# A change to a kernel

A Trainium2 kernel in Tile for eight cores. Each change is traced through the code before it is run; then its result is given, and at the end why.

## The inputs

From the reference program:

~~~python
kernel_name = 'mk_xattn_ffn_d1_seqx_r4_693b3c'
~~~

The reference program's inputs, by name, type and shape, before any split over the cores:

~~~text
x: bfloat16 [8, 512, 256]
ctx_1024: bfloat16 [8, 512, 256]
L0_xattn_Wq: bfloat16 [256, 256]
L0_xattn_Wkv: bfloat16 [256, 512]
L0_xattn_Wout: bfloat16 [256, 256]
L0_xattn_bout: bfloat16 [256]
L0_ffn_q_node_w: bfloat16 [15, 256]
L0_ffn_q_node_b: bfloat16 [15]
L0_ffn_q_w1: bfloat16 [16, 256, 64]
L0_ffn_q_b1: bfloat16 [16, 64]
L0_ffn_q_w2: bfloat16 [16, 64, 256]
L0_ffn_q_b2: bfloat16 [16, 256]
L0_ffn_k_node_w: bfloat16 [15, 256]
L0_ffn_k_node_b: bfloat16 [15]
L0_ffn_k_w1: bfloat16 [16, 256, 64]
L0_ffn_k_b1: bfloat16 [16, 64]
L0_ffn_k_w2: bfloat16 [16, 64, 256]
L0_ffn_k_b2: bfloat16 [16, 256]
L0_ffn_v_node_w: bfloat16 [15, 256]
L0_ffn_v_node_b: bfloat16 [15]
L0_ffn_v_w1: bfloat16 [16, 256, 64]
L0_ffn_v_b1: bfloat16 [16, 64]
L0_ffn_v_w2: bfloat16 [16, 64, 256]
L0_ffn_v_b2: bfloat16 [16, 256]
~~~

## The kernel

This version passes the check below.

~~~python
import numpy as np
import ml_dtypes
from contextlib import ExitStack
from concourse import mybir
import concourse.bass as bass
F32 = mybir.dt.float32
BF = mybir.dt.bfloat16
FP = mybir.dt.float16
I32 = mybir.dt.int32
A = mybir.ActivationFunctionType
O = mybir.AluOpType
AX = mybir.AxisListType
PSUM = bass.MemoryType.PSUM
BIG = float(2.0 ** 100)
TREES = ("q", "k", "v")
ORDER = (1, 0, 2)
def input_shard_spec():
    m = ("core_a", "core_b", "hbm")
    return {"x": (m, None, None), "ctx_1024": (m, None, None)}
def _tree_tables():
    mask = np.zeros((48, 3, 8, 128), np.float32)
    sel = np.zeros((48, 48), np.float32)
    for leaf in range(16):
        cur, col = 0, np.zeros(16, np.float32)
        for lev in range(4):
            bit = (leaf >> (3 - lev)) & 1
            col[cur] = 1.0 if bit else -1.0
            col[15] -= 1.0 if bit else 0.0
            cur = 2 * cur + 1 + bit
        for t in range(3):
            c, half = leaf // 2, leaf % 2
            mask[t * 16:t * 16 + 16, t, c, half * 64:half * 64 + 64] = BIG * col[:, None]
            col3 = col.copy()
            col3[15] += 1.0
            sel[t * 16:t * 16 + 16, t * 16 + leaf] = col3
    return mask.reshape(48, -1), sel
def kernel(tc, ins, outs):
    nc = tc.nc
    bf = ml_dtypes.bfloat16
    mask_np, sel_np = _tree_tables()
    idn = np.zeros((128, 129), np.float32)
    idn[:, 0:128] = np.eye(128)
    idn[:, 128] = -1.0 * (np.arange(128) // 16 % 2 == 1)
    mask_d = nc.inline_tensor(mask_np.astype(bf), name="masktab")
    sel_d = nc.inline_tensor(sel_np.astype(bf), name="seltab")
    idn_d = nc.inline_tensor(idn, name="idn")
    idb_d = nc.inline_tensor(np.eye(128, dtype=bf), name="idb")
    idf_d = nc.inline_tensor(np.eye(128, dtype=np.float16), name="idf")
    with ExitStack() as es:
        es.enter_context(tc.manual_schedule())
        W = es.enter_context(tc.tile_pool(name="w", bufs=1))
        D = es.enter_context(tc.tile_pool(name="d", bufs=1))
        T = es.enter_context(tc.tile_pool(name="t", bufs=2))
        PP = es.enter_context(tc.tile_pool(name="pp", bufs=4))
        psO = es.enter_context(tc.tile_pool(name="psO", bufs=1, space=PSUM))
        psM = es.enter_context(tc.tile_pool(name="psM", bufs=3, space=PSUM))
        psSx = ExitStack()
        psS = psSx.enter_context(tc.tile_pool(name="psS", bufs=1, space=PSUM))
        x = D.tile([128, 4, 256], BF, name="x")
        ctx = D.tile([128, 4, 256], BF, name="ctx")
        idb = W.tile([128, 128], BF, name="idb")
        idf = W.tile([128, 128], FP, name="idf")
        ident = W.tile([128, 129], F32, name="ident")
        wq = W.tile([128, 2, 256], BF, name="wq")
        wkv = W.tile([128, 2, 512], BF, name="wkv")
        wo = W.tile([128, 2, 256], BF, name="wo")
        bo = W.tile([128, 256], BF, name="bo")
        nwt = W.tile([48, 256], BF, name="nwt")
        nb = W.tile([48, 1], BF, name="nb")
        b1r = W.tile([24, 128], BF, name="b1r")
        b2 = W.tile([128, 3, 256], BF, name="b2")
        w1s = W.tile([128, 3, 16, 2, 64], BF, name="w1s")
        w1 = W.tile([128, 3, 2, 16, 64], BF, name="w1")
        w2 = W.tile([128, 3, 8, 256], BF, name="w2")
        mask = W.tile([128, 3, 8, 128], BF, name="mask")
        selw = W.tile([128, 48], BF, name="selw")
        wqd = W.tile([128, 2, 16, 2, 16], BF, name="wqd")
        wkd = W.tile([128, 2, 16, 2, 16], BF, name="wkd")
        V = D.tile([128, 8, 16, 17], FP, name="V")
        gT = D.tile([128, 4, 128], FP, name="gT")
        selT = D.tile([128, 4, 128], FP, name="selT")
        warm = W.tile([128, 512], BF, name="warm")
        epsc = W.tile([128, 1], F32, name="epsc")
        mhalf = W.tile([128, 1], F32, name="mhalf")
        nc.gpsimd.memset(warm[:], 0.0)
        nc.gpsimd.memset(nwt[:], 0.0)
        nc.gpsimd.memset(nb[:], 1.0)
        xr = ins["x"][0].rearrange("(t p) d -> p t d", p=128)
        nc.sync.dma_start(out=x[:, 0], in_=xr[:, 0])
        nc.scalar.dma_start(out=idb[:], in_=idb_d[:, :])
        nc.sync.dma_start(out=ctx[:], in_=ins["ctx_1024"][0].rearrange("(t p) d -> p t d", p=128))
        nc.scalar.dma_start(out=ident[:], in_=idn_d[:, :])
        nc.sync.dma_start(out=wkv[:], in_=ins["L0_xattn_Wkv"][:, :].rearrange("(p k) n -> p k n", k=2))
        nc.sync.dma_start(out=wq[:], in_=ins["L0_xattn_Wq"][:, :].rearrange("(p k) n -> p k n", k=2))
        nc.sync.dma_start(out=x[:, 1:4], in_=xr[:, 1:4])
        nc.sync.dma_start(out=wo[:], in_=ins["L0_xattn_Wout"][:, :].rearrange("(p k) n -> p k n", k=2))
        nc.sync.dma_start(out=bo[:], in_=ins["L0_xattn_bout"][:].rearrange("(a n) -> a n", a=1).to_broadcast([128, 256]))
        nc.vector.memset(epsc[:], 1e-5)
        nc.vector.memset(mhalf[:], -0.5)
        nc.scalar.preload_act_table_set("natural_log_exp_and_others")
        nc.gpsimd.memset(V[:, :, :, 16:17], 1.0)
        nc.gpsimd.memset(b2[:].bitcast(I32), 0.0)
        nc.gpsimd.memset(selw[:].bitcast(I32), 0.0)
        nc.vector.memset(gT[:].bitcast(I32), 0.0)
        nc.vector.memset(selT[:].bitcast(I32), 0.0)
        nc.gpsimd.memset(mask[:].bitcast(I32), 0.0)
        for t, n in enumerate(TREES):
            nc.sync.dma_start(out=nwt[t * 16:t * 16 + 15, :], in_=ins[f"L0_ffn_{n}_node_w"][:, :])
            nc.sync.dma_start(out=b1r[t * 8:t * 8 + 8, :], in_=ins[f"L0_ffn_{n}_b1"][:, :].rearrange("(c l) h -> c (l h)", l=2))
            with nc.allow_non_contiguous_dma(reason="small bias vectors"):
                nc.sync.dma_start(out=nb[t * 16:t * 16 + 15, :], in_=ins[f"L0_ffn_{n}_node_b"][:].rearrange("(n a) -> n a", a=1))
            nc.sync.dma_start(out=b2[t * 16:t * 16 + 16, t, :], in_=ins[f"L0_ffn_{n}_b2"][:, :])
        nc.sync.dma_start(out=selw[0:48, :], in_=sel_d[:, :])
        nc.sync.dma_start(out=mask[0:48], in_=mask_d[:, :].rearrange("p (t c j) -> p t c j", t=3, c=8))
        for t in ORDER:
            n = TREES[t]
            nc.sync.dma_start(out=w1s[:, t], in_=ins[f"L0_ffn_{n}_w1"][:, :, :].rearrange("l (p k) h -> p l k h", k=2))
            nc.sync.dma_start(out=w2[:, t], in_=ins[f"L0_ffn_{n}_w2"][:, :, :].rearrange("(c l) h o -> (l h) c o", l=2))
        nc.sync.dma_start(out=idf[:], in_=idf_d[:, :])
        pw = psO.tile([128, 512], F32, name="po")
        for i in range(5):
            nc.tensor.matmul(pw[:], warm[:, 0:128], warm[:], start=True, stop=True)
        xnT = D.tile([128, 2, 512], FP, name="xnT")
        xnL = D.tile([128, 2, 512], FP, name="xnL")
        ctxT = D.tile([128, 2, 512], BF, name="ctxT")
        qx = D.tile([128, 4, 512], FP, name="qx")
        kT = D.tile([128, 4, 1024], FP, name="kT")
        nwT = W.tile([128, 2, 48], BF, name="nwT")
        st = D.tile([128, 4, 6], F32, name="st")
        mv = D.tile([128, 4, 2], F32, name="mv")
        lv = D.tile([128, 4], F32, name="lv")
        rs = D.tile([128, 4], F32, name="rs")
        xf = D.tile([128, 4, 256], F32, name="xf")
        xb = D.tile([128, 4, 256], F32, name="xb")
        b1f = W.tile([128, 24], F32, name="b1f")
        nbneg = W.tile([48, 1], F32, name="nbneg")
        wk4 = wkv[:, :, 0:256].rearrange("p k (h d) -> p k h d", h=16)
        wq4 = wq[:].rearrange("p k (h d) -> p k h d", h=16)
        wkg = [[wkd[:, k, 4 * g:4 * g + 4].rearrange("p h u d -> p (h u d)") for k in range(2)] for g in range(4)]
        wqg = [[wqd[:, k, 4 * g:4 * g + 4].rearrange("p h u d -> p (h u d)") for k in range(2)] for g in range(4)]
        def x_norm(ts):
            for t in ts:
                nc.vector.bn_stats(st[:, t, :], x[:, t, :])
            for t in ts:
                nc.vector.bn_aggr(mv[:, t, :], st[:, t, :])
            c = slice(ts[0], ts[-1] + 1)
            nc.scalar.activation(lv[:, c], mv[:, c, 1], A.Ln, bias=epsc[:])
            nc.scalar.activation(rs[:, c], lv[:, c], A.Exp, scale=-0.5)
        def x_scale(ts):
            for t in ts:
                nc.vector.tensor_scalar(xf[:, t, :], x[:, t, :], mv[:, t, 0:1], rs[:, t:t + 1], op0=O.subtract, op1=O.mult)
        def copy(eng, out, in_):
            if eng == "act":
                nc.scalar.copy(out, in_)
            else:
                nc.vector.tensor_copy(out, in_)
        def ctx_t(t):
            pt = psM.tile([128, 2, 128], BF, name="pm")
            for k in range(2):
                nc.tensor.transpose(pt[:, k, :], ctx[:, t, k::2], idb[:])
            nc.scalar.copy(ctxT[:, :, t * 128:t * 128 + 128], pt[:])
        def ctx_k(g, eng):
            pk = psM.tile([128, 512], F32, name="pm")
            for k in range(2):
                nc.tensor.matmul(pk[:], wkg[g][k], ctxT[:, k, :], start=(k == 0), stop=(k == 1))
            copy(eng, kT[:, g, 0:512], pk[:])
        def proj_v(kb, eng):
            src = ctxT if kb < 4 else xnT
            c0 = (kb % 4) * 128
            ps = psM.tile([128, 256], F32, name="pm")
            for k in range(2):
                nc.tensor.matmul(ps[:], src[:, k, c0:c0 + 128], wkv[:, k, 256:512], start=(k == 0), stop=(k == 1))
            copy(eng, V[:, kb, :, 0:16], ps[:].rearrange("p (h d) -> p h d", h=16))
        def xprep(t, eng):
            c = slice(t * 128, t * 128 + 128)
            pt = psM.tile([128, 2, 128], F32, name="pm")
            for k in range(2):
                nc.tensor.transpose(pt[:, k, :], xf[:, t, k::2], ident[:, 0:128])
            copy(eng, xnT[:, :, c], pt[:])
            nc.vector.tensor_tensor(xnL[:, :, c], pt[:], xnT[:, :, c], op=O.subtract)
            yield
            for g2 in range(0, 4, 2):
                ps = psM.tile([128, 2, 128], F32, name="pm")
                for g in range(2):
                    for i, (k, src) in enumerate(((0, xnT), (1, xnT), (0, xnL), (1, xnL))):
                        nc.tensor.matmul(ps[:, g, :], wqg[g2 + g][k], src[:, k, c], start=(i == 0), stop=(i == 3))
                qh = T.tile([128, 2, 128], FP, name="qh")
                copy(eng, qh[:], ps[:])
                nc.vector.scalar_tensor_tensor(qx[:, g2:g2 + 2, c], qh[:], ident[:, 128:129], ps[:], op0=O.mult, op1=O.add)
                yield
            pk = psM.tile([128, 4, 128], F32, name="pm")
            for g in range(4):
                for k in range(2):
                    nc.tensor.matmul(pk[:, g, :], wkg[g][k], xnT[:, k, c], start=(k == 0), stop=(k == 1))
            nc.vector.tensor_copy(kT[:, :, 512 + t * 128:640 + t * 128], pk[:])
            yield
            proj_v(4 + t, "dve")
            yield
        def small_weights():
            ptn = psM.tile([128, 2, 48], BF, name="pm")
            for k in range(2):
                nc.tensor.transpose(ptn[:, k, :], nwt[:, k::2], idb[0:48, 0:48])
            nc.vector.tensor_copy(nwT[:], ptn[:])
            ptb = psM.tile([128, 24], BF, name="pm")
            nc.tensor.transpose(ptb[:], b1r[:], idb[0:24, 0:24])
            nc.vector.tensor_copy(b1f[:], ptb[:])
            nc.vector.tensor_scalar(nbneg[:], nb[:], -1.0, None, op0=O.mult)
            yield
        x_norm([0])
        x_scale([0])
        for u in range(2):
            for k in range(2):
                nc.vector.tensor_copy(wkd[:, k, :, u, :], wk4[:, k])
        for u in range(2):
            for k in range(2):
                nc.vector.tensor_copy(wqd[:, k, :, u, :], wq4[:, k])
        for t in range(4):
            ctx_t(t)
        xp0 = xprep(0, "act")
        next(xp0)
        ctx_k(0, "act")
        next(xp0)
        next(xp0)
        x_norm([1, 2, 3])
        for t in range(4):
            nc.gpsimd.tensor_add(xb[:, t], x[:, t], bo[:])
        x1 = D.tile([128, 4, 256], F32, name="x1")
        q2T = D.tile([128, 2, 512], FP, name="q2T")
        k2T = D.tile([128, 2, 512], FP, name="k2T")
        v2 = D.tile([128, 4, 256], FP, name="v2")
        class Fill:
            pass
        def s_fill(t, units):
            f = Fill()
            f.units = units
            s = psS.tile([128, 4, 4, 128], F32, name="s")
            for u, (g, kb) in enumerate(units):
                for j in range(4):
                    r = 32 * j
                    nc.tensor.matmul(s[:, j, u, :], kT[r:r + 32, g, kb * 128:kb * 128 + 128],
                                     qx[r:r + 32, g, t * 128:t * 128 + 128], start=True, stop=True,
                                     skip_group_check=True)
            f.P = PP.tile([128, 4, 4, 128], FP, name="P")
            nc.scalar.activation(f.P[:], s[:], A.Exp, scale=0.25)
            if units[0][1] == 4 + t:
                for j in range(4):
                    nc.gpsimd.affine_select(f.P[:, j], f.P[:, j], pattern=[[0, 4], [1, 128]],
                                            compare_op=O.is_ge, fill=0.0, base=0, channel_multiplier=-1)
            return f
        def av(po, f, first):
            for u, (g, kb) in enumerate(f.units):
                for j in range(4):
                    h = 4 * g + j
                    nc.tensor.matmul(po[:, h, :], f.P[:, j, u, :], V[:, kb, h, :], start=(first and u + j == 0), stop=True,
                                     skip_group_check=True)
        stream = []
        for t in range(4):
            if t == 0:
                fills = [[(g, kb) for kb in range(4)] for g in range(4)]
                fills.insert(2, [(g, 4) for g in range(4)])
            else:
                fills = [[(g, kb) for g in range(4)] for kb in range(4 + t)]
                fills.insert(len(fills) - 2, [(g, 4 + t) for g in range(4)])
            for i, units in enumerate(fills):
                stream.append((t, units, i == len(fills) - 3, i == len(fills) - 1))
        xTs = {}
        tail = [False]
        def chain(t, po, nap=0):
            rd = T.tile([128, 16], F32, name="rd")
            nc.vector.reciprocal(rd[:], po[:, :, 16])
            o = T.tile([128, 16, 16], F32, name="o")
            nc.vector.tensor_tensor(o[:], po[:, :, 0:16], rd[:].unsqueeze(2).to_broadcast([128, 16, 16]), op=O.mult)
            yield
            pt = psM.tile([128, 2, 128], F32, name="pm")
            of = o[:].rearrange("p h d -> p (h d)")
            for k in range(2):
                nc.tensor.transpose(pt[:, k, :], of[:, k::2], ident[:, 0:128])
            oT = T.tile([128, 2, 2, 128], FP, name="oT")
            nc.vector.tensor_copy(oT[:, 0], pt[:])
            nc.vector.tensor_tensor(oT[:, 1], pt[:], oT[:, 0], op=O.subtract)
            yield
            ps = psM.tile([128, 256], F32, name="pm")
            for i in range(2):
                for k in range(2):
                    nc.tensor.matmul(ps[:], oT[:, i, k, :], wo[:, k, :], start=(i + k == 0), stop=(i + k == 2))
            nc.vector.tensor_tensor(x1[:, t, :], ps[:], xb[:, t, :], op=O.add)
            st2 = T.tile([128, 6], F32, name="st2")
            mv2 = T.tile([128, 2], F32, name="mv2")
            rs2 = T.tile([128, 1], F32, name="rs2")
            nc.vector.bn_stats(st2[:], x1[:, t, :])
            nc.vector.bn_aggr(mv2[:], st2[:])
            nc.vector.tensor_scalar(rs2[:], mv2[:, 1:2], 1e-5, None, op0=O.add)
            nc.gpsimd.tensor_tensor(rs2[:], rs2[:], mhalf[:, 0:1], op=O.pow)
            yield
            xn2 = T.tile([128, 256], F32, name="xn2")
            nc.vector.tensor_scalar(xn2[:], x1[:, t, :], mv2[:, 0:1], rs2[:], op0=O.subtract, op1=O.mult)
            yield
            pt = psM.tile([128, 2, 128], F32, name="pm")
            for k in range(2):
                nc.tensor.transpose(pt[:, k, :], xn2[:, k::2], ident[:, 0:128])
            xT = T.tile([128, 2, 2, 128], FP, name="xT")
            nc.vector.tensor_copy(xT[:, 0], pt[:])
            nc.vector.tensor_tensor(xT[:, 1], pt[:], xT[:, 0], op=O.subtract)
            xTs[t] = xT
            yield
            ps = psM.tile([48, 128], F32, name="pm")
            for i in range(2):
                for k in range(2):
                    nc.tensor.matmul(ps[:], nwT[:, k, :], xT[:, i, k, :], start=(i + k == 0), stop=(i + k == 2))
            nc.vector.tensor_scalar(gT[0:48, t, :], ps[:], nbneg[:], None, op0=O.is_ge)
            yield
            ps = psM.tile([48, 128], F32, name="pm")
            nc.tensor.matmul(ps[:], selw[:], gT[:, t, :], start=True, stop=True)
            nc.vector.tensor_scalar(selT[0:48, t, :], ps[:], 0.0, None, op0=O.max)
        def ffn(t, order):
            tok = slice(t * 128, t * 128 + 128)
            xT = xTs[t]
            hids = {}
            def l1(tr):
                hid = T.tile([128, 8, 128], FP, name="hid", bufs=3)
                hids[tr] = hid
                for g in range(2):
                    ph = psM.tile([128, 4, 128], F32, name="pm")
                    for i in range(4):
                        c = 4 * g + i
                        nc.tensor.matmul(ph[:, i, :], mask[:, tr, c, :], gT[:, t, :], start=True, stop=False)
                        for k in range(2):
                            nc.tensor.matmul(ph[:, i, :], w1[:, tr, k, 2 * c:2 * c + 2, :].rearrange("p l h -> p (l h)"),
                                             xT[:, 0, k, :], start=False, stop=(k == 1))
                        if i == 1:
                            yield
                    if tail[0] and g == 1:
                        for i in range(4):
                            c = 4 * g + i
                            nc.scalar.activation(hid[:, c, :], ph[:, i, :], A.Relu, bias=b1f[:, 8 * tr + c:8 * tr + c + 1])
                    else:
                        hb = T.tile([128, 4, 128], FP, name="hb")
                        nc.vector.scalar_tensor_tensor(hb[:], ph[:], -30000.0,
                                                       b1f[:, 8 * tr + 4 * g:8 * tr + 4 * g + 4].unsqueeze(2).to_broadcast([128, 4, 128]),
                                                       op0=O.max, op1=O.add)
                        nc.vector.tensor_scalar(hid[:, 4 * g:4 * g + 4, :], hb[:], 0.0, None, op0=O.max)
                    yield
            def l2(tr):
                hid = hids[tr]
                if tr < 2:
                    pq = psM.tile([128, 2, 128], F32, name="pm")
                    for oc in range(2):
                        nc.tensor.matmul(pq[:, oc, :], b2[:, tr, oc * 128:oc * 128 + 128], selT[:, t, :], start=True, stop=False)
                        for c in range(8):
                            nc.tensor.matmul(pq[:, oc, :], w2[:, tr, c, oc * 128:oc * 128 + 128], hid[:, c, :],
                                             start=False, stop=(c == 7))
                        if oc == 0:
                            yield
                    dst = q2T if tr == 0 else k2T
                    nc.vector.tensor_copy(dst[:, :, tok], pq[:])
                else:
                    pq = psM.tile([128, 256], F32, name="pm")
                    nc.tensor.matmul(pq[:], selT[:, t, :], b2[:, 2, :], start=True, stop=False)
                    for c in range(8):
                        nc.tensor.matmul(pq[:], hid[:, c, :], w2[:, 2, c, :], start=False, stop=(c == 7))
                        if c == 3:
                            yield
                    nc.vector.tensor_copy(v2[:, t, :], pq[:])
                yield
            a, b, c = order
            yield from l1(a)
            yield from l1(b)
            yield from l2(a)
            if t == 3:
                yield from l2(b)
                yield from l1(c)
            else:
                yield from l1(c)
                yield from l2(b)
            yield from l2(c)
        heavy = []
        chains = []
        def run(queue, n):
            while n > 0 and queue:
                if next(queue[0], "end") == "end":
                    queue.pop(0)
                else:
                    n -= 1
        def first_slot():
            ctx_k(1, "dve")
            yield
            next(xp0)
            yield
            ctx_k(2, "act")
            x_scale([1])
            yield
            proj_v(0, "dve")
            proj_v(1, "dve")
            yield
            proj_v(2, "dve")
            proj_v(3, "dve")
            yield
            ctx_k(3, "act")
            yield
            next(xp0)
            yield
            x_scale([2, 3])
        heavy.append(first_slot())
        heavy.append(xprep(1, "dve"))
        heavy.append(small_weights())
        heavy.append(xprep(2, "dve"))
        heavy.append(xprep(3, "dve"))
        held, ready, po = [], [], {}
        SLOT = [5, 4, 4, 4, 3] + [3] * 6 + [2, 2, 3, 2, 2, 3, 2] + [2, 3, 2, 2, 2, 3, 2, 2]
        def do_av(item):
            t, f, last = item
            first = t not in po
            if first:
                po[t] = psO.tile([128, 16, 17], F32, name="po")
            av(po[t], f, first)
            if last:
                chains.append(chained(t))
        def chained(t):
            yield from chain(t, po[t])
            heavy.append(ffn(t, ORDER))
        for i, (t, units, is_diag, is_last) in enumerate(stream):
            f = s_fill(t, units)
            run(chains, 1)
            for item in ready:
                do_av(item)
            if is_diag:
                held.append((t, f, False))
                ready = []
            elif held and not is_last:
                ready = [(t, f, False)]
                ready, nxt = [], [(t, f, False)]
                ready = nxt
            elif held:
                for item in held:
                    do_av(item)
                held = []
                ready = [(t, f, True)]
            else:
                ready = [(t, f, is_last)]
            if i in (1, 4, 7):
                tt = ORDER[i // 3]
                nc.gpsimd.tensor_copy(w1[:, tt].bitcast(I32).rearrange("p k l h -> p l k h"), w1s[:, tt].bitcast(I32))
            n = SLOT[i]
            run(heavy, n - 1)
            run(chains, 1)
            run(heavy, 1)
        for item in ready:
            do_av(item)
        psSx.close()
        psT = es.enter_context(tc.tile_pool(name="psT", bufs=4, space=PSUM))
        every = [D.tile([128, 8, 256], BF, name=f"every{t}") for t in range(4)]
        res = [D.tile([128, 256], BF, name=f"res{t}") for t in range(4)]
        mx = [D.tile([128, 2], F32, name=f"mx{t}") for t in range(4)]
        nm = [D.tile([128, 1], F32, name=f"nm{t}") for t in range(4)]
        sm = [D.tile([128, 1], F32, name=f"sm{t}") for t in range(4)]
        rc = [D.tile([128, 1], F32, name=f"rc{t}") for t in range(4)]
        p2 = [D.tile([128, 512], FP, name=f"p2{t}") for t in range(4)]
        pT = [D.tile([128, 4, 128], FP, name=f"pT{t}") for t in range(4)]
        s2, pa = [None] * 4, [None] * 4
        def scores2(t, c0, c1):
            if s2[t] is None:
                s2[t] = psT.tile([128, 512], F32, name="s2")
            for oc in range(2):
                nc.tensor.matmul(s2[t][:, c0:c1], q2T[:, oc, t * 128:t * 128 + 128], k2T[:, oc, c0:c1],
                                 start=(oc == 0), stop=(oc == 1))
            i = 0 if c0 == 0 else 1
            nc.vector.tensor_reduce(mx[t][:, i:i + 1], s2[t][:, c0:c1], axis=AX.X, op=O.max)
        def softmax2(t):
            if t < 3:
                nc.vector.tensor_scalar(nm[t][:], mx[t][:, 0:1], mx[t][:, 1:2], -1.0 / 16, op0=O.max, op1=O.mult)
            else:
                nc.vector.tensor_scalar(nm[t][:], mx[t][:, 0:1], -1.0 / 16, None, op0=O.mult)
            nc.scalar.activation(p2[t][:], s2[t][:], A.Exp, bias=nm[t][:], scale=1.0 / 16, accum_out=sm[t][:])
            nc.vector.reciprocal(rc[t][:], sm[t][:])
        def transpose2(t, eng):
            pt = psM.tile([128, 4, 128], FP, name="pm")
            for kb in range(4):
                nc.tensor.transpose(pt[:, kb, :], p2[t][:, kb * 128:kb * 128 + 128], idf[:])
            copy(eng, pT[t][:], pt[:])
        def av2(t, kbs):
            if pa[t] is None:
                pa[t] = psT.tile([128, 256], F32, name="s2")
            for kb in kbs:
                nc.tensor.matmul(pa[t][:], pT[t][:, kb, :], v2[:, kb, :], start=(kb == 0), stop=(kb == 3))
        tail[0] = True
        n_scores = 0
        while chains:
            run(chains, 1)
            if not chains:
                break
            run(heavy, 4)
            if not heavy:
                if n_scores < 3:
                    scores2(n_scores, 0, 384)
                    n_scores += 1
        last = heavy.pop()
        while heavy:
            run(heavy, 1)
        while n_scores < 3:
            scores2(n_scores, 0, 384)
            n_scores += 1
        steps = lambda n: [next(last) for _ in range(n)]
        steps(4)
        steps(4)
        steps(2)
        for t in range(3):
            scores2(t, 384, 512)
        softmax2(0)
        steps(2)
        scores2(3, 0, 512)
        softmax2(1)
        steps(2)
        softmax2(2)
        transpose2(0, "dve")
        steps(2)
        softmax2(3)
        transpose2(1, "act")
        av2(0, range(3))
        steps(1)
        transpose2(2, "dve")
        av2(1, range(3))
        steps(1)
        transpose2(3, "act")
        av2(2, range(3))
        av2(3, range(3))
        for t in range(4):
            av2(t, [3])
            nc.vector.scalar_tensor_tensor(res[t][:], pa[t][:], rc[t][:], x1[:, t, :], op0=O.mult, op1=O.add)
        with tc.collective(replica_groups=[list(range(8))], shared_outs=[e[:] for e in every], sems=4) as cc:
            for t in range(4):
                cc.remote_dma_broadcast_einops(every[t][:], res[t][:], remote_sem=cc.sems[t], repeat="R p f -> S p R f")
            for t in range(4):
                cc.wait_inc(cc.sems[t], 16, acquire=[every[t][:]])
        for t in range(4):
            eng = nc.sync if t % 2 == 0 else nc.scalar
            eng.dma_start(out=outs[0][:, t * 128:t * 128 + 128, :].rearrange("r p f -> p r f"), in_=every[t][:])
~~~

## The check

Each version is built for the chip and then run in the instruction-level simulator with its race detector on. The run must end, and the outputs must be finite and agree with the reference within bounds. A version can fail by a data race, a semaphore race, a deadlock, NaN or inf, wrong values, a read of memory that it has not written, or a refusal by the build. The simulator fills memory that was never written with NaN and refuses most reads of bytes that still belong to an earlier tile. Tile gives a tile its slot at its first write; tiles of one tag take their slots in the order in which the code first writes them, while other ready work may be reordered; a deadlock over slots is found when the kernel is built.

## Change 1, to the kernel above

~~~diff
--- before.py
+++ after.py
@@ -138,9 +138,9 @@
         wq4 = wq[:].rearrange("p k (h d) -> p k h d", h=16)
         wkg = [[wkd[:, k, 4 * g:4 * g + 4].rearrange("p h u d -> p (h u d)") for k in range(2)] for g in range(4)]
         wqg = [[wqd[:, k, 4 * g:4 * g + 4].rearrange("p h u d -> p (h u d)") for k in range(2)] for g in range(4)]
+        def x_stats(t):
+            nc.vector.bn_stats(st[:, t, :], x[:, t, :])
         def x_norm(ts):
-            for t in ts:
-                nc.vector.bn_stats(st[:, t, :], x[:, t, :])
             for t in ts:
                 nc.vector.bn_aggr(mv[:, t, :], st[:, t, :])
             c = slice(ts[0], ts[-1] + 1)
@@ -164,38 +164,37 @@
             for k in range(2):
                 nc.tensor.matmul(pk[:], wkg[g][k], ctxT[:, k, :], start=(k == 0), stop=(k == 1))
             copy(eng, kT[:, g, 0:512], pk[:])
-        def proj_v(kb, eng):
-            src = ctxT if kb < 4 else xnT
-            c0 = (kb % 4) * 128
-            ps = psM.tile([128, 256], F32, name="pm")
-            for k in range(2):
-                nc.tensor.matmul(ps[:], src[:, k, c0:c0 + 128], wkv[:, k, 256:512], start=(k == 0), stop=(k == 1))
-            copy(eng, V[:, kb, :, 0:16], ps[:].rearrange("p (h d) -> p h d", h=16))
-        def xprep(t, eng):
+        def proj_v(kbs, eng):
+            ps = psM.tile([128, len(kbs), 256], F32, name="pm")
+            for i, kb in enumerate(kbs):
+                src = ctxT if kb < 4 else xnT
+                c0 = (kb % 4) * 128
+                for k in range(2):
+                    nc.tensor.matmul(ps[:, i], src[:, k, c0:c0 + 128], wkv[:, k, 256:512], start=(k == 0), stop=(k == 1))
+            copy(eng, V[:, kbs[0]:kbs[-1] + 1, :, 0:16], ps[:].rearrange("p k (h d) -> p k h d", h=16))
+        def x_t(t, eng):
             c = slice(t * 128, t * 128 + 128)
             pt = psM.tile([128, 2, 128], F32, name="pm")
             for k in range(2):
                 nc.tensor.transpose(pt[:, k, :], xf[:, t, k::2], ident[:, 0:128])
             copy(eng, xnT[:, :, c], pt[:])
             nc.vector.tensor_tensor(xnL[:, :, c], pt[:], xnT[:, :, c], op=O.subtract)
-            yield
-            for g2 in range(0, 4, 2):
-                ps = psM.tile([128, 2, 128], F32, name="pm")
-                for g in range(2):
-                    for i, (k, src) in enumerate(((0, xnT), (1, xnT), (0, xnL), (1, xnL))):
-                        nc.tensor.matmul(ps[:, g, :], wqg[g2 + g][k], src[:, k, c], start=(i == 0), stop=(i == 3))
-                qh = T.tile([128, 2, 128], FP, name="qh")
-                copy(eng, qh[:], ps[:])
-                nc.vector.scalar_tensor_tensor(qx[:, g2:g2 + 2, c], qh[:], ident[:, 128:129], ps[:], op0=O.mult, op1=O.add)
-                yield
+        def proj_q(t, g0, ng, eng):
+            c = slice(t * 128, t * 128 + 128)
+            ps = psM.tile([128, ng, 128], F32, name="pm")
+            for g in range(ng):
+                for i, (k, src) in enumerate(((0, xnT), (1, xnT), (0, xnL), (1, xnL))):
+                    nc.tensor.matmul(ps[:, g, :], wqg[g0 + g][k], src[:, k, c], start=(i == 0), stop=(i == 3))
+            qh = T.tile([128, ng, 128], FP, name="qh")
+            copy(eng, qh[:], ps[:])
+            nc.vector.scalar_tensor_tensor(qx[:, g0:g0 + ng, c], qh[:], ident[:, 128:129], ps[:], op0=O.mult, op1=O.add)
+        def proj_k(t, eng):
+            c = slice(t * 128, t * 128 + 128)
             pk = psM.tile([128, 4, 128], F32, name="pm")
             for g in range(4):
                 for k in range(2):
                     nc.tensor.matmul(pk[:, g, :], wkg[g][k], xnT[:, k, c], start=(k == 0), stop=(k == 1))
-            nc.vector.tensor_copy(kT[:, :, 512 + t * 128:640 + t * 128], pk[:])
-            yield
-            proj_v(4 + t, "dve")
-            yield
+            copy(eng, kT[:, :, 512 + t * 128:640 + t * 128], pk[:])
         def small_weights():
             ptn = psM.tile([128, 2, 48], BF, name="pm")
             for k in range(2):
@@ -205,7 +204,7 @@
             nc.tensor.transpose(ptb[:], b1r[:], idb[0:24, 0:24])
             nc.vector.tensor_copy(b1f[:], ptb[:])
             nc.vector.tensor_scalar(nbneg[:], nb[:], -1.0, None, op0=O.mult)
-            yield
+        x_stats(0)
         x_norm([0])
         x_scale([0])
         for u in range(2):
@@ -216,11 +215,13 @@
                 nc.vector.tensor_copy(wqd[:, k, :, u, :], wq4[:, k])
         for t in range(4):
             ctx_t(t)
-        xp0 = xprep(0, "act")
-        next(xp0)
+        x_t(0, "act")
         ctx_k(0, "act")
-        next(xp0)
-        next(xp0)
+        x_stats(1)
+        x_stats(2)
+        proj_q(0, 0, 2, "act")
+        x_stats(3)
+        proj_q(0, 2, 2, "act")
         x_norm([1, 2, 3])
         for t in range(4):
             nc.gpsimd.tensor_add(xb[:, t], x[:, t], bo[:])
@@ -381,32 +382,51 @@
                     queue.pop(0)
                 else:
                     n -= 1
-        def first_slot():
+        def early():
             ctx_k(1, "dve")
             yield
-            next(xp0)
+            proj_k(0, "dve")
+            x_scale([1])
             yield
             ctx_k(2, "act")
-            x_scale([1])
-            yield
-            proj_v(0, "dve")
-            proj_v(1, "dve")
-            yield
-            proj_v(2, "dve")
-            proj_v(3, "dve")
+            yield
+            proj_v([0, 1], "act")
+            yield
+            x_t(1, "dve")
+            yield
+            proj_v([2, 3], "act")
             yield
             ctx_k(3, "act")
             yield
-            next(xp0)
-            yield
+            proj_v([4], "dve")
             x_scale([2, 3])
-        heavy.append(first_slot())
-        heavy.append(xprep(1, "dve"))
-        heavy.append(small_weights())
-        heavy.append(xprep(2, "dve"))
-        heavy.append(xprep(3, "dve"))
+            yield
+            proj_q(1, 0, 2, "dve")
+            yield
+            proj_q(1, 2, 2, "dve")
+            yield
+            proj_k(1, "act")
+            yield
+            proj_v([5], "dve")
+            yield
+            x_t(2, "dve")
+            yield
+            small_weights()
+            yield
+            x_t(3, "dve")
+            yield
+            for t in (2, 3):
+                proj_q(t, 0, 2, "dve")
+                yield
+                proj_q(t, 2, 2, "dve")
+                yield
+                proj_k(t, "act")
+                yield
+                proj_v([4 + t], "dve")
+                yield
+        heavy.append(early())
         held, ready, po = [], [], {}
-        SLOT = [5, 4, 4, 4, 3] + [3] * 6 + [2, 2, 3, 2, 2, 3, 2] + [2, 3, 2, 2, 2, 3, 2, 2]
+        SLOT = [5, 3, 2, 3, 2] + [2, 2, 2, 2, 3, 3] + [2, 3, 2, 3, 2, 3, 2] + [2, 3, 2, 3, 2, 3, 2, 2]
         def do_av(item):
             t, f, last = item
             first = t not in po
~~~

### Trace

1. The diff, hunk by hunk.
 - `x_stats(t)` is split out of `x_norm`; it touches `st` and `x`.
 - `proj_v(kbs, eng)` takes a list. Its `pm` tile is `[128, len(kbs), 256]` F32, and one copy goes into `V[:, kbs[0]:kbs[-1] + 1, :, 0:16]`.
 - `xprep` is split into `x_t` (`xnT`, `xnL`), `proj_q` (`qh`, `qx`) and `proj_k` (`kT` from column 512).
 - `small_weights` loses its yield and becomes a plain call.
 - The prologue calls `x_stats(0..3)`, `x_t(0)`, `ctx_k(0)` and two `proj_q(0, ...)`.
 - One generator `early()` replaces `first_slot`, three `xprep` and `small_weights` on `heavy`.
 - `SLOT` has new counts.

2. Statistics. `x_norm([0])` follows `x_stats(0)`. `x_norm([1, 2, 3])` follows `x_stats(1)`, `x_stats(2)` and `x_stats(3)`. Each `bn_aggr` therefore reads a written `st[:, t, :]`. `x_scale([1])` and `x_scale([2, 3])` come later, inside `early`, after `rs` is written. This closes.

3. PSUM for the wider `proj_v`. Two blocks of 256 F32 make 2 * 256 * 4 = 2048 bytes, exactly one bank. Do the two `start` flags harm each other? For i=0 the k loop runs start then stop, and only then does i=1 start. The Trainium skill's PSUM page says that `first_mm` clears bits and not data, so block 0's finished sums stay. The banks are `psO` 1, `psM` 3 and `psS` 4, which makes 8, unchanged. `proj_q` with ng=2 keeps `[128, 2, 128]`, as before.

4. Operands of the new copies. `proj_v([0, 1], "act")` issues `nc.scalar.copy` from PSUM F32 into SBUF FP16; ScalarE reads PSUM and writes SBUF. The output `V[:, 0:2, :, 0:16]` and the input `p k h d` both have shape 128, 2, 16, 16. `proj_k(t, "act")` copies 128, 4, 128 on both sides. These are legal.

5. Numbering the units of `early`, one per yield:
 - 1 `ctx_k(1)`
 - 2 `proj_k(0)` and `x_scale([1])`
 - 3 `ctx_k(2)`
 - 4 `proj_v([0, 1])`
 - 5 `x_t(1)`
 - 6 `proj_v([2, 3])`
 - 7 `ctx_k(3)`
 - 8 `proj_v([4])` and `x_scale([2, 3])`
 - 9 and 10 `proj_q(1, ...)`
 - 11 `proj_k(1)`
 - 12 `proj_v([5])`
 - 13 `x_t(2)`
 - 14 `small_weights()`
 - 15 `x_t(3)`
 - 16 to 19 tile 2 (q, q, k, v)
 - 20 to 23 tile 3.

 `run(queue, n)` takes one off n per yield, so slot i runs exactly `SLOT[i]` units while the generator lasts. `SLOT` has 5+6+7+8 = 26 entries, and the stream has 5+6+7+8 = 26 fills.

6. Slots by hand. i=0 runs units 1-5; i=1 (3) runs 6-8; i=2 (2) runs 9-10; i=3 (3) runs 11-13; i=4 (2) runs 14-15; i=5 to i=8 (2 each) run 16-23.

7. Are `kT` and `qx` ready for each fill?
 - Fill 0 uses g=0, kb 0..3: `ctx_k(0)` and `proj_q(0, 0, 2)` are in the prologue.
 - Fill 1 uses g=1: unit 1, in slot 0.
 - Fill 2 is the diagonal kb=4: unit 2.
 - Fill 3 uses g=2: unit 3. Fill 4 uses g=3: unit 7, in slot 1.
 - Fill 5 opens t=1 and needs `qx` of tile 1: units 9 and 10, in slot 2.
 - Fill 8 is the diagonal kb=5: unit 11.
 - Fill 11 opens t=2: units 16 and 17, in slot 5. Its diagonal is at i=15, after unit 18.
 - t=3 opens at i=18, after unit 21.

 All are written first.

8. Is `V` ready for each `av`? At i=0 the last branch sets `ready = [(t, f, is_last)]` with fill 0, whose units are (0,0), (0,1), (0,2), (0,3). At i=1 the body runs in this order: `f = s_fill(t, units)`, `run(chains, 1)`, then `for item in ready: do_av(item)`, and only later `run(heavy, n - 1)`. So fill 0's `av` is issued with only slot 0's units 1-5 done.
 It reads `V[:, kb, h, :]`, 17 columns, for kb = 0, 1, 2, 3 and h = 0..3. Unit 4 wrote kb 0 and 1. Kb 2 and 3 are written by unit 6, which slot 1 runs after that `do_av`.

9. Does anything else write `V[:, 2:4, :, 0:16]` earlier? The only other writer of `V` is `nc.gpsimd.memset(V[:, :, :, 16:17], 1.0)`, which writes column 16 only. The prologue has no `proj_v` call. In the old version slot 0's five units were `ctx_k(1)`, `next(xp0)`, `ctx_k(2)`, `proj_v` 0 and 1, then `proj_v` 2 and 3, so the fifth unit filled these blocks; now `x_t(1)` takes that place.
 Could scheduling put unit 6 first? Dependencies are taken in program order, so the later copy into `V[:, 2:4]` is a write after that read and is held behind it. The matmuls for u=2 and u=3 read bytes that nothing has written, on every schedule.

10. What those bytes hold. `V` is a tile of pool `D` with bufs=1 and a tag of its own, so no earlier tile sits there; the memory is fresh and holds the simulator's NaN. Heads 0..3 of `po[0]` would turn NaN, then `o`, `x1[:, 0]` and `res[0]`. The NaN follows from the unwritten read.

11. Remaining `V` reads. Fill 1's `av` is at i=2, after unit 6. The held diagonal kb=4 is consumed at i=4, after unit 8. For t=1 the held kb=5 is used at i=10, after unit 12. Kb=6 and 7 are written in slots 6 and 8, well before use. Only fill 0 is early.

12. `small_weights` is unit 14, in slot 4. The chain of t=0 is appended at i=5, when its last `av` is issued, so `nwT` and `nbneg` precede the gate matmul, and `b1f` precedes the FFN. This closes.

13. Weighing. One fault stands, certain on every schedule: at i=1, `av` of fill 0 reads `V` blocks 2 and 3, columns 0..15, before `proj_v([2, 3], "act")` exists in program order. No race comes with it, since the tracked order is definite, only wrong. The forecast is a read of never-written memory, with NaN as its consequence.

Verdict before the run: it reads memory that it has not written, or goes out of bounds (chance of passing: 3 in 100).

### Result

The version read memory that it had not written, or went out of bounds.

~~~text
concourse.bass_interp.WorkerFailure: Worker process crashed during simulation: 1 (exit code 1), 2 (exit code 1), 3 (exit code 1), 4 (exit code 1), 5 (exit code 1), 6 (exit code 1), 7 (exit code 1), 8 (exit code 1)
Worker 1 raised RuntimeError: Attempt to read data for sbuf tensor V_137 (id: 26) accessed memory that's partially uninitialized
(The other workers' errors are in this exception's `raised`, and on stderr.)
~~~

## Trying a fix

Steps 8 and 9 found this fault. The message's sbuf tensor V_137 is tile `V`, and "partially uninitialized" fits them: of the 17 columns that such a matmul reads in blocks 2 and 3, column 16 is written, columns 0..15 are not. Exchanging units 5 and 6 puts `proj_v([2, 3], "act")` into slot 0, before fill 0's `av`.

~~~diff
--- before.py
+++ after.py
@@ -393,7 +393,7 @@
             proj_v([0, 1], "act")
             yield
+            proj_v([2, 3], "act")
+            yield
             x_t(1, "dve")
-            yield
-            proj_v([2, 3], "act")
             yield
             ctx_k(3, "act")
~~~

Slot 0 now ends with the projection of `V` blocks 2 and 3, so all four blocks precede the `av` at i=1. `x_t(1)` becomes unit 6 in slot 1, after `x_scale([1])` in unit 2 and before `proj_q(1, ...)` in units 9 and 10. The unit count stays 23 and no tile grows, so `SLOT`, banks and later chains keep their places. What remains is a second fault that the early stop hid; none shows in the recount. Chance of passing: 93 in 100.

The patched version passed the check.

The run confirms that the exchange cures the fault; the patched version was not run on a chip. The patch adds no wait of its own and drops none of the regrouping. It gives up only the place of `x_t(1, "dve")` in slot 0. The forecast's worry about a hidden second fault did not come true in this check. The recount shows no other `av` ahead of its `V` blocks, so no other place needs mending.

## Why change 1 failed

The deciding rule is that Tile's dependencies follow traced order: a write traced after a read cannot supply it, and is instead held behind it. Step 9 uses this rule. Before the change the write was traced first, so Tile made the `av` matmuls wait for it. The count gave that order: `SLOT[0]` was 5, and the fifth unit of `first_slot` ended with the projection of blocks 2 and 3.

A chip would be harmed too: those matmuls would take leftover SBUF bytes as values (not run).

The trace in hindsight. Step 8 decided it, by setting the five units of slot 0 against the four kb of fill 0 and the place of `do_av` before `run(heavy, n - 1)`. Step 9 holds as well: no other line writes those columns earlier.

The first result settles the unwritten read. The NaN chain of step 10 was never reached, since the simulator stopped at the read. The patched version's pass bears out the wider `proj_v` tile, the ScalarE copies and the order of the later slots.

To carry over. When units in a generator are regrouped and a slot count decides how many run per trip, list the units finished before each consumer is issued and check that they, or code traced before them, write every block it reads.
